# A change to a kernel

A Trainium2 kernel in raw Bass. Each change is traced through the code before it is run; then its result is given, and at the end why.

## The inputs

From the reference program:

~~~python
kernel_name = 'mk_adj_ffn_d1_adj_r2_70d53b'
~~~

The reference program's inputs, by name, type and shape:

~~~text
x: float32 [16, 512, 128]
adj: float32 [16, 512, 512]
L0_gnn_w_se: float32 [3, 128]
L0_gnn_b_se: float32 [3]
L0_gnn_conv1_w: float32 [128, 128, 1]
L0_gnn_bn1_g: float32 [128]
L0_gnn_bn1_b: float32 [128]
L0_gnn_bn1_m: float32 [128]
L0_gnn_bn1_v: float32 [128]
L0_gnn_conv2_w: float32 [128, 128, 17]
L0_gnn_bn2_g: float32 [128]
L0_gnn_bn2_b: float32 [128]
L0_gnn_bn2_m: float32 [128]
L0_gnn_bn2_v: float32 [128]
L0_gnn_w_msg: float32 [128, 128]
L0_gnn_b_msg: float32 [128]
L0_gnn_w_ih: float32 [384, 256]
L0_gnn_b_ih: float32 [384]
L0_gnn_w_hh: float32 [384, 128]
L0_gnn_b_hh: float32 [384]
L0_ffn_gamma: float32 [128]
L0_ffn_beta: float32 [128]
L0_ffn_Wr: float32 [128, 8]
L0_ffn_br: float32 [8]
L0_ffn_W1: float32 [8, 128, 256]
L0_ffn_b1: float32 [8, 256]
L0_ffn_W2: float32 [8, 256, 128]
L0_ffn_b2: float32 [8, 128]
~~~

## The kernel

This version passes the check below. Parts that the changes do not touch are left out, as marked.

~~~python
from contextlib import ExitStack
import numpy as np
import concourse.bass as bass
from concourse import mybir
F32 = mybir.dt.float32
F32R = mybir.dt.float32r
U32 = mybir.dt.uint32
I32 = mybir.dt.int32
ALU = mybir.AluOpType
ACT = mybir.ActivationFunctionType
AX = mybir.AxisListType
P = 128
GRAPHS = 16
# ... lines 14 to 20 left out
EXPERTS = 8
HALVES = 2
TOP = 2
EPS = 1e-5
TILE = 256
TT = TILE // P
SLOTS = 4
FIRST = 5
RING = 2 * SLOTS
DENSE = 2
ROUTED = GRAPHS - DENSE
TILES = ROUTED * NODES * TOP // TILE + EXPERTS - 1
STREAMED = SLOTS * (GRAPHS - FIRST)
LAST = TILES - STREAMED
# ... lines 35 to 41 left out
TAKEN = SLOTS * TILE
# ... lines 43 to 48 left out
CONV_A = 3
# ... lines 50 to 52 left out
IH = CONV_B + TAPS_B
HH = IH + 6
CONV_S = HH + 3
# ... lines 56 to 68 stand in the diff
C_DU = C_TRI + P
C_DV = C_DU + 1
C_IOTA = C_DV + 1
C_BASE = C_IOTA + EXPERTS + 1
C_START = C_BASE + EXPERTS
C_TID = C_START + EXPERTS
# ... lines 75 to 85 stand in the diff
ROOT_MAGIC = 0x5F3759DF
ROUTER_GAP = 3
ROUTER_PRE = 12
# ... lines 89 to 96 left out
def constants():
    c = np.zeros((P, CCOLS), np.float32)
# ... lines 99 to 107 left out
    c[:, C_BASE:C_BASE + EXPERTS] = np.arange(EXPERTS) * REGION
    c[:, C_START:C_START + EXPERTS] = np.arange(EXPERTS) * REGION // P
    c[:, C_TID:C_TID + NT] = np.arange(P)[:, None] + P * np.arange(NT) - NODES
# ... lines 111 to 116 stand in the diff
    r[:, R_ID] = (TOKENS + np.arange(LAST * TILE)).astype(np.uint32).view(np.float32)
    return r
def gnn_moe(nc, x, adj_t, weights, vectors, consts, pads, routed, w_all, out):
# ... lines 120 to 122 left out
    with ExitStack() as ctx:
        def sb(name, shape, dt=F32):
            return ctx.enter_context(nc.sbuf_tensor(name, shape, dt))
        def bank(name):
            return ctx.enter_context(nc.psum_tensor(name, [P, 512], F32))
        def sem(name):
            return ctx.enter_context(nc.semaphore(name))
        with ExitStack() as early:
# ... lines 131 to 133 left out
            gates_raw = once("gates_raw", [P, 9 * P])
            w1_raw = once("w1_raw", [P, 16 * P])
            w_s = once("w_s", [P, EXPERTS, XCOLS], F32R)
# ... lines 137 to 143 stand in the diff
        ge = [sb(f"ge{i}", [P, HALVES, TILE]) for i in range(2)]
        pick_w = [sb(f"pick_w{i}", [P, TT, EXPERTS]) for i in range(4)]
        own_w = [sb(f"own_w{i}", [P, TT]) for i in range(4)]
# ... lines 147 to 153 stand in the diff
        dv = sb("dv", [P, 10])
        cst = sb("cst", [P, CCOLS])
        tri_r = sb("tri_r", [P, P], F32R)
# ... lines 157 to 195 left out
        x1_d = [sb(f"x1_d{i}", [P, NT, P]) for i in range(DENSE - 1)] + [x1]
        w_d = [sb(f"w_d{i}", [P, NT, EXPERTS]) for i in range(DENSE)]
        rows = [sb(f"row{i}", [P, NT, ROW]) for i in range(2)]
# ... lines 199 to 213 left out
        y_last = [tile[:, t, h * TILE:(h + 1) * TILE].rearrange("p (t d) -> p t d", t=TT)
                  for tile in (adj, ex) for t in range(NT) for h in range(NODES // TILE)]
        y_last += [x_ln[:, t:t + TT, :] for t in range(0, NT, TT)]
        y_last += [gh[:, 0:TILE].rearrange("p (t d) -> p t d", t=TT)]
        ids = sb("ids", [P, LAST, TT], U32)
# ... lines 219 to 247 left out
        LOGITS, RANKS, COUNTS = C2[:, 0:32], C2[:, 32:64], C2[:, 64:64 + EXPERTS]
        XT, HID, YO = (H1, G2), (H0, G0), (Y, G1)
        w_loaded, w_hi_done, w_lo_done = (
            {name: sem(f"{what}_{name}") for name in parts} for what in ("w_loaded", "w_hi", "w_lo"))
        vec_loaded, ident_loaded, cst_loaded = sem("vec_loaded"), sem("ident_loaded"), sem("cst_loaded")
        conv_summed = sem("conv_summed")
        zeroed, rows_set, ones_set, half_set = sem("zeroed"), sem("rows_set"), sem("ones_set"), sem("half_set")
        dv_step, dv_pow = sem("dv_step"), sem("dv_pow")
        w1_loaded, w2_loaded, w1_hi, w12_ready, w12_stored = map(
            sem, ("w1_loaded", "w2_loaded", "w1_hi", "w12_ready", "w12_stored"))
        beta_set, pe_br, br_set, pe_b1, b1_set = map(sem, ("beta_set", "pe_br", "br_set", "pe_b1", "b1_set"))
        pads_stored, add_begun = sem("pads_stored"), sem("add_begun")
        x_ln_loaded, x_res_loaded, adj_loaded, out_set = map(
            sem, ("x_ln_loaded", "x_res_loaded", "adj_loaded", "out_set"))
        rows_out = [sem(f"rows_out{i}") for i in range(2)]
        pe_xnT, pe_xT, pe_conv1, pe_s, pe_msg, pe_router, pe_dist, pe_rank, pe_conv2, pe_msgT = map(
            sem, ("pe_xnT", "pe_xT", "pe_conv1", "pe_s", "pe_msg", "pe_router", "pe_dist", "pe_rank",
                  "pe_conv2", "pe_msgT"))
        pe_conv_s = sem("pe_conv_s")
        pe_nmp, pe_r, pe_z, pe_hn, pe_n, pe_outT = map(sem, ("pe_nmp", "pe_r", "pe_z", "pe_hn", "pe_n", "pe_outT"))
        xnT_f32, xlT_f32, h1_f32, s_f32, msg_f32, msg_done, gap_tanh, uv_hi, exp_done = map(
            sem, ("xnT_f32", "xlT_f32", "h1_f32", "s_f32", "msg_f32", "msg_done", "gap_tanh", "uv_hi", "exp_done"))
        both_f32, xc_hi, nmp_hi, r_tanh, z_tanh, gh_f32, n_tanh = map(
            sem, ("both_f32", "xc_hi", "nmp_hi", "r_tanh", "z_tanh", "gh_f32", "n_tanh"))
        ln1_step, xl_ready, ln2_step, nb_done, xn_ready, x1_ready, rstd = map(
            sem, ("ln1_step", "xl_ready", "ln2_step", "nb_done", "xn_ready", "x1_ready", "rstd"))
        xlT_hi, xlT_split, odd_hi, odd_split = map(sem, ("xlT_hi", "xlT_split", "odd_hi", "odd_split"))
        rt_step, uv_split, a_prod, xc_pre, xc_split = map(
            sem, ("rt_step", "uv_split", "a_prod", "xc_pre", "xc_split"))
        diff_f32, diff_hi, diff_split = map(sem, ("diff_f32", "diff_hi", "diff_split"))
        nmp_split, gate_step, gru_step, xc_base = map(sem, ("nmp_split", "gate_step", "gru_step", "xc_base"))
        root_step = sem("root_step")
        tab_step, xd_hi, xd_split = map(sem, ("tab_step", "xd_hi", "xd_split"))
# ... lines 281 to 289 stand in the diff
            return w_lo[:, block * P:block * P + width]
        def is_graph(g, n):
            return isinstance(g, int) and g == n
        def flat(tile):
            return tile[:, :, :].rearrange("p t d -> p (t d)")
        def tile_of(g, j):
            n = SLOTS * (g - FIRST) + j
            return n, n % RING, 16 * (n // RING + 1)
        def x1_of(d):
            return x1 if d < ROUTED else x1_d[d - ROUTED]
        def router_first(d):
            return ROUTER_STEPS * min(d, ROUTED) + DENSE_STEPS * max(0, d - ROUTED)
        def last_items():
            dense = [(q, e, u, k) for k, (e, graphs) in enumerate(DENSE_LOADS) for q in graphs
                     for u in range(NODES // TILE)]
            m, n, k = STREAMED, STREAMED, FRONT
# ... lines 306 to 308 left out
            while n < STREAMED + LAST or k < len(dense):
                if n < STREAMED + LAST:
                    yield m, n, n % RING, 16 * (n // RING + 1)
                    m, n = m + 1, n + 1
                if n > STREAMED + SPACED or n == STREAMED + LAST:
# ... lines 314 to 316 left out
        items = list(last_items())
        number = {item[1]: item[0] for item in items if len(item) == 4}
        def bank_set(m):
            return 0 if m < STREAMED else m % 2
        def is_tile(item):
            return len(item) == 4
        def last_of_load(k):
            return max(item[0] for item in items if not is_tile(item) and item[4] == k)
        def loads_in_order():
            at = [(last_of_load(k - DENSE_BUFFERS), 1, k) for k in range(DENSE_BUFFERS, len(DENSE_LOADS))]
            at += [(number.get(n - AHEAD, STREAMED), 0, n) for n in range(STREAMED, STREAMED + LAST)]
            return [entry[1:] for entry in sorted(at)]
        def run(iteration):
            for g in range(GRAPHS):
                iteration(g, tail=g > 0, more=g < GRAPHS - 1, moe=g >= FIRST)
        block = ctx.enter_context(nc.Block())
        @block.sync
        def _(sp):
            def load(name):
                first, blocks, raw = parts[name]
                sp.dma_start(raw, weights[:, first * P:(first + blocks) * P]).then_inc(w_loaded[name], 16)
            sp.dma_start(x_ln[:], x_v[0]).then_inc(x_ln_loaded, 16)
            sp.dma_start(vec[:], vectors).then_inc(vec_loaded, 16)
            sp.dma_start(cst[:, 0:P], consts[:, 0:P]).then_inc(ident_loaded, 16)
            for name in ("first", "conv_a", "conv_b"):
                load(name)
            sp.dma_start(cst[:, P:], consts[:, P:]).then_inc(cst_loaded, 16)
            sp.dma_start(adj[:], adj_v[0]).then_inc(adj_loaded, 16)
            load("gates")
            sp.wait_ge(xl_ready, 1)
            sp.dma_start(x_ln[:], x_v[1]).then_inc(x_ln_loaded, 16)
# ... lines 348 to 353 stand in the diff
                sp.dma_start(xt[j][:], routed[bass.ds(at, TILE), :].rearrange("(t p) c -> p t c", p=P)).then_inc(
                    xt_in[j], 16)
                sp.dma_start(w_t[j][:].bitcast(F32), w_all[bass.ds(e, 1), :, :].rearrange("e p h -> p (e h)")).then_inc(
                    w_in[j], 16)
            def choice(table, i):
                at = sp.value_load(t_start[table][0:1, i:i + 1], min_val=0, max_val=DUMMY + (LAST - 1) * TILE)
                e = sp.value_load(t_expert[table][0:1, i:i + 1], min_val=0, max_val=EXPERTS - 1)
                return at, e
# ... lines 362 to 368 stand in the diff
            def iteration(g, tail, more, moe):
                d = g - 1
                def batch_load(of, j):
                    n, slot, loads = tile_of(of, j)
                    if n >= RING:
                        sp.wait_ge(added, 16 * TT * (n - RING + 1))
                    tile_loads(slot, *chosen[j])
                if g == 1:
                    sp.wait_ge(w12_ready, 2)
                    sp.dma_start(w_all.rearrange("e p h -> p e h"), w_s[:].bitcast(F32)).then_inc(w12_stored, 16)
                if moe:
                    sp.wait_ge(gru_step, 3 * d + 3)
                    batch_load(g, 2)
                if tail:
                    sp.wait_ge(x1_ready, d + 1)
                    if moe:
# ... lines 385 to 410 left out
            for k in range(DENSE_BUFFERS):
                dense_loads(k)
            sp.wait_ge(tab_step, TAB_STEPS * (ROUTED - 1 - TAB_FIRST) + LAST_STEPS)
            for e in range(EXPERTS):
                at = sp.value_load(t_pad[0:1, e:e + 1], min_val=e * REGION, max_val=e * REGION + TOKENS)
                sp.dma_start(routed[bass.ds(at, TILE), :], pads[0:TILE, :]).then_inc(pads_stored, 16)
# ... lines 417 to 419 left out
            def last_loads(n):
                at, e = choice(2, n - STREAMED)
                if n < STREAMED + LANDED:
                    sp.wait_ge(added, 16 * TT * (n - LANDED + 1))
                else:
# ... lines 425 to 431 stand in the diff
                if is_dense:
                    dense_loads(i)
                else:
                    last_loads(i)
            for q in range(DENSE):
                sp.wait_ge(y_done, max(item[0] for item in items if not is_tile(item) and item[1] == q) + 1)
                sp.dma_start(out_v[ROUTED + q], x1_d[q][:]).then_inc(out_set, 16)
            sp.wait_ge(out_set, 16 * (GRAPHS + 1))
            sp.wait_ge(added, 16 * TT * (STREAMED + LAST))
        @block.tensor
        def _(pe):
            ident = cst[:, C_ID:C_ID + P]
# ... lines 444 to 447 left out
            def transposes(psum, tile):
                for t in range(NT):
                    last = pe.transpose(psum[:, t * P:(t + 1) * P], tile[:, t * P:(t + 1) * P], ident)
                return last
            def row_transposes(psum, tile, blocks):
                for t in range(blocks):
                    last = pe.transpose(psum[:, t * P:(t + 1) * P], tile[:, t, 0:P], ident)
                return last
            def conv_sum(a, b):
                for i in range(a, b):
                    w = CONV_S + i if i < TAPS_B else CONV_A + i
                    last = product(C2[:, 0:HALF], w, cv_h[:, 2, i:i + HALF], cv_l[:, 2, i:i + HALF],
                                   start=(i == 0), stop=(i == TAPS_A - 1))
                if b == TAPS_A:
                    last.then_inc(pe_conv_s, 1)
            def conv_diff(a, b):
                for k in range(a, b):
                    h, i = divmod(k, TAPS_A)
                    last = product(C2[:, h * HALF:(h + 1) * HALF], CONV_A + k, cv_h[:, h, i:i + HALF],
                                   cv_l[:, h, i:i + HALF], start=(i == 0), stop=(k in (TAPS_A - 1, TAPS - 1)))
                if b == TAPS:
                    last.then_inc(pe_conv2, 1)
            def dist(j):
                pe.matmul(DIST[j][:], u_s[:, j * P:(j + 1) * P], v_s[:], start=True, stop=True).then_inc(pe_dist, 1)
            def turn(n, j, loads, s=0, free=1):
                pe.wait_ge(xt_in[j], loads)
                if n > 0:
                    pe.wait_ge(xT_split, n + 1 - free)
                row_transposes(XT[s], xt[j], TT).then_inc(pe_xtT, 1)
            def hidden_products(psum, w, x_h, x_l):
                for h in range(HALVES):
                    half = psum[:, h * TILE:(h + 1) * TILE]
                    pe.matmul(half, w[:, h * P:(h + 1) * P], x_h, start=True, stop=False)
                    pe.matmul(half, w[:, h * P:(h + 1) * P], x_l, start=False, stop=False)
                    last = pe.matmul(half, w[:, (2 + h) * P:(3 + h) * P], x_h, start=False, stop=True)
                last.then_inc(pe_h, 1)
            def hidden(n, j, loads, m=None):
                m = n if m is None else m
                pe.wait_ge(xT_split, n + 1)
                pe.wait_ge(w_in[j], loads)
                if m > 0:
                    pe.wait_ge(gelu_done, m if m <= STREAMED else m - 1)
                hidden_products(HID[bank_set(m)], w_t[j], xT_h[n % 2][:], xT_l[n % 2][:])
            def dense_hidden(m, q, e, u, k):
                pe.wait_ge(xd_split, q + 1)
                pe.wait_ge(wd_in[k % DENSE_BUFFERS], 16 * (k // DENSE_BUFFERS + 1))
                pe.wait_ge(gelu_done, m - 1)
# ... lines 495 to 513 stand in the diff
                    pe.wait_ge(nmp_split, g)
                product(G0[:], CONV1, xlT_h[:], xlT_l[:]).then_inc(pe_conv1, 1)
            def head(g):
                if not is_graph(g, 0):
                    pe.wait_ge(r_tanh, g)
                product(G2[:], SE, xlT_h[:], xlT_l[:]).then_inc(pe_s, 1)
                if not is_graph(g, 0):
                    pe.wait_ge(z_tanh, g)
                product(G1[:], MSG, xlT_h[:], xlT_l[:]).then_inc(pe_msg, 1)
            def iteration(g, tail, more, moe):
                d = g - 1
                def tile_a(j):
                    if moe:
# ... lines 527 to 537 stand in the diff
                        last = pe.matmul(H0[:, n:n + 1], w1_raw[:, n * P:(n + 1) * P], vec[:, V_BETA:V_BETA + 1],
                                         start=True, stop=True)
                    last.then_inc(pe_b1, 1)
                tile_a(0)
                if is_graph(g, 0):
# ... lines 543 to 556 left out
                if is_graph(g, 0):
# ... lines 558 to 561 left out
                if is_graph(g, 0):
                    pe.wait_ge(rows_set, 1)
                if is_graph(g, 1):
# ... lines 565 to 581 left out
                if is_graph(g, 0):
# ... lines 583 to 593 left out
                if tail:
                    pe.wait_ge(xnT_f32, d + 1)
                    pe.wait_ge(xc_pre, g + 1)
                    for t in range(NT):
                        last = pe.matmul(LOGITS[:, t * EXPERTS:(t + 1) * EXPERTS], xnT[:, t * P:(t + 1) * P], wr_g[:],
                                         start=True, stop=True)
                    last.then_inc(pe_router, 1)
                pe.wait_ge(gh_f32, g + 1)
                for j in range(NT):
                    pe.wait_ge(a_prod, NT * g + j + 1)
                    last = pe.matmul(G0[:], msg_t[:, j, :], ex[:, j, :], start=(j == 0), stop=(j == NT - 1))
                last.then_inc(pe_nmp, 1)
# ... lines 606 to 636 left out
            pe.matmul(H0[:, 16:16 + EXPERTS], beta_b[:], vec[:, V_WR:V_WR + EXPERTS], start=True,
# ... lines 638 to 645 left out
            idle(IDLE_CONV)
            run(iteration)
            g = GRAPHS - 1
# ... lines 649 to 655 stand in the diff
                if 0 <= i + 1 < len(items):
                    if is_tile(items[i + 1]):
                        m, n, j, loads = items[i + 1]
# ... lines 659 to 668 stand in the diff
                if i == AT_SUM:
                    pe.wait_ge(gru_step, 3 * g + 3)
                    transposes(M, gr).then_inc(pe_outT, 1)
# ... lines 672 to 674 left out
                if i == AT_ROUTE:
                    pe.wait_ge(xnT_f32, g + 1)
                    for t in range(NT):
                        last = pe.matmul(M[:, t * EXPERTS:(t + 1) * EXPERTS], xnT[:, t * P:(t + 1) * P], wr_g[:],
                                         start=True, stop=True)
                    last.then_inc(pe_router, 1)
        @block.scalar
        def _(act):
# ... lines 683 to 689 left out
            def turned(n, s=0, before=None):
                act.wait_ge(pe_xtT, n + 1)
                if n >= 2:
                    act.wait_ge(pe_h, n - 1 if before is None else before + 1)
                nc.scalar.copy(xT_h[n % 2][:], XT[s][:, 0:TILE]).then_inc(xT_hi, 1)
            def gelu(m, w):
                act.wait_ge(pe_h, m + 1)
                if m >= 2:
                    act.wait_ge(pe_y, m - 1)
                for h in range(HALVES):
# ... lines 700 to 711 stand in the diff
                    act.wait_ge(rows_out[d % 2], 16 * NT * TOP * (d // 2))
                else:
                    act.wait_ge(zeroed, 3)
                for t in range(NT):
                    last = nc.scalar.activation(rows[d % 2][:, t, 0:P], x1_of(d)[:, t, :], ACT.Identity, scale=rs[:, t:t + 1],
                                                bias=nb[:, t:t + 1])
                last.then_inc(xn_ready, 1)
# ... lines 719 to 724 left out
            def first(g):
                act.wait_ge(pe_conv1, g + 1)
                if not is_graph(g, 0):
                    act.wait_ge(diff_split, g)
                nc.scalar.activation(h1[:, PAD:PAD + NODES], G0[:], ACT.Relu, scale=dv[:, D_SC1:D_SC1 + 1],
                                     bias=dv[:, D_BI1:D_BI1 + 1]).then_inc(h1_f32, 1)
            def iteration(g, tail, more, moe):
                d = g - 1
                def tile_turned(j):
                    if (moe and (j < SLOTS or more)) or (g == FIRST - 1 and j == SLOTS):
                        turned(tile_of(g, j)[0])
                def tile_gelu(j):
                    if moe:
# ... lines 738 to 752 stand in the diff
                nc.scalar.copy(v_s[96:P, :], s_f[96:P, :]).then_inc(uv_hi, 1)
                tile_gelu(0)
                tile_turned(1)
                act.wait_ge(pe_msg, g + 1)
                nc.scalar.activation(msg_f, G1[:], ACT.Relu, bias=vec[:, V_BM:V_BM + 1]).then_inc(msg_f32, 1)
# ... lines 758 to 761 left out
                if is_graph(g, 0):
                    w_hi_part("gates")
                act.wait_ge(pe_conv_s, g + 1)
                if tail:
# ... lines 766 to 772 stand in the diff
                    act.wait_ge(pe_dist, NT * g + j + 1)
                    nc.scalar.activation(ex[:, j, :], DIST[j][:], ACT.Exp, scale=2.0).then_inc(exp_done, 1)
                if is_graph(g, 0):
                    act.wait_ge(w1_loaded, 16)
                    nc.scalar.activation(w_s[:, :, 0:2 * P], w1_raw[:].rearrange("p (e h) -> p e h", e=EXPERTS),
                                         ACT.Copy, scale=vec[:, V_GAMMA:V_GAMMA + 1]).then_inc(w1_hi, 1)
                tile_gelu(1)
# ... lines 780 to 786 stand in the diff
                act.wait_ge(pe_hn, g + 1)
                nc.scalar.activation(gh[:], G0[:], ACT.Identity, scale=0.5,
                                     bias=dv[:, D_N:D_N + 1]).then_inc(gh_f32, 1)
                if more:
                    turned_hi(g + 1)
                act.wait_ge(xc_pre, g + 1)
                nc.scalar.activation(xc_h[:], xc[:], ACT.Relu).then_inc(xc_hi, 1)
                tile_gelu(2)
# ... lines 795 to 801 stand in the diff
                nc.scalar.activation(tr[:], G2[:], ACT.Tanh, scale=0.5,
                                     bias=dv[:, D_R:D_R + 1]).then_inc(r_tanh, 1)
                act.wait_ge(pe_z, g + 1)
                nc.scalar.activation(tz[:], G1[:], ACT.Tanh, scale=0.5,
                                     bias=dv[:, D_Z:D_Z + 1]).then_inc(z_tanh, 1)
# ... lines 807 to 811 left out
                nc.scalar.activation(nn[:], tr[:], ACT.Tanh, bias=vec[:, V_IH + 2:V_IH + 3]).then_inc(n_tanh, 1)
# ... lines 813 to 818 left out
            first(0)
            w_hi_part("conv_s")
# ... lines 821 to 827 stand in the diff
                    turned(n, bank_set(m), number[n - 2] if n - 2 in number else n - 2)
                if i + 1 >= 0 and i + 1 < len(items):
                    item = items[i + 1]
                    if is_tile(item):
                        act.wait_ge(w_in[item[2]], item[3])
                        gelu(item[0], w_t[item[2]])
# ... lines 834 to 842 stand in the diff
                    act.wait_ge(pe_xnT, d + 1)
                    act.wait_ge(xd_split, DENSE - 1)
# ... lines 845 to 848 left out
        def _(pool):
            def add(n):
                j = n % RING
                pool.wait_ge(y_done, n + 1)
                if n > 0:
                    pool.wait_ge(added, 16 * TT * n)
                for t in range(TT):
                    nc.gpsimd.indirect_dma_start(
                        out=out, out_offset=bass.IndirectOffsetOnAxis(
                            ap=xt[j][:, t, R_ID:R_ID + 1].bitcast(U32), axis=0),
                        in_=y_t[j][:, t, :], in_offset=None, compute_op=ALU.add).then_inc(added, 16)
            run_starts = []
            def load_starts(a, b):
                for i in range(a, b):
                    run_starts.append(pool.value_load(t_run[0:1, i:i + 1], min_val=16 * TT * STREAMED,
                                                      max_val=16 * TT * (STREAMED + LAST)))
            def last_add(n, m):
                i = n - STREAMED
                pool.wait_ge(y_done, m + 1)
                pool.wait_ge(added, run_starts[i])
                pool.nop().then_inc(add_begun, 1)
                for t in range(TT):
                    nc.gpsimd.indirect_dma_start(
                        out=out, out_offset=bass.IndirectOffsetOnAxis(ap=ids[:, i, t:t + 1], axis=0),
                        in_=y_last[i][:, t, :], in_offset=None, compute_op=ALU.add).then_inc(added, 16)
            def iteration(g, tail, more, moe):
                d = g - 1
                def tile_add(j):
                    n = tile_of(g, 0)[0] + j
                    if moe and n >= 0:
# ... lines 879 to 884 left out
                if moe:
# ... lines 886 to 914 left out
            add(STREAMED - 1)
            pool.wait_ge(out_set, 16 * (ROUTED + 1))
            pool.wait_ge(pads_stored, 16 * (EXPERTS + 3))
            for item in items:
                if is_tile(item):
                    last_add(item[1], item[0])
        @block.vector
        def _(dve):
            def w_lo_part(name):
                first, blocks, raw = parts[name]
                cols = slice(first * P, (first + blocks) * P)
                dve.wait_ge(w_hi_done[name], 1)
                nc.vector.tensor_tensor(w_lo[:, cols], raw, w_hi[:, cols].bitcast(F32),
                                        ALU.subtract).then_inc(w_lo_done[name], 1)
            def split(src, dst_h, dst_l, hi_done, lo_done, g):
                nc.vector.tensor_copy(dst_h, src).then_inc(hi_done, 1)
                dve.wait_ge(hi_done, g + 1)
                nc.vector.tensor_tensor(dst_l, src, dst_h.bitcast(F32), ALU.subtract).then_inc(lo_done, 1)
            def stack(tile, src, pattern, a=0, b=P):
                return nc.vector.scalar_tensor_tensor(out=tile[a:b, :], in0=tile[a:b, :].bitcast(F32),
                                                      scalar=cst[a:b, pattern:pattern + 1], in1=src[a:b, :],
# ... lines 936 to 949 left out
            def statistics(src, which, step, g, scale, bias):
                for t in range(NT):
                    last = nc.vector.bn_stats(st[:, which, t, :], src[:, t, :])
                last.then_inc(step, 1)
                dve.wait_ge(step, 3 * g + 1)
                carry_wait()
                for t in range(NT):
                    last = nc.vector.bn_aggr(mv[:, which, t, :], st[:, which, t, :])
                last.then_inc(step, 1)
# ... lines 959 to 991 left out
            def normalize_x(graph):
                if graph == 0:
                    dve.wait_ge(rstd, 1)
                for t in range(NT):
                    last = nc.vector.tensor_scalar(xl[:, t, :], x_ln[:, t, :], mv[:, 1, t, 0:1],
                                                   rs[:, NT + t:NT + t + 1], ALU.subtract, ALU.mult)
                last.then_inc(xl_ready, 1)
            def split_lo(graph):
                dve.wait_ge(xlT_hi, graph + 1)
                nc.vector.tensor_tensor(xlT_l[:], M[:], xlT_h[:].bitcast(F32), ALU.subtract).then_inc(xlT_split, 1)
            def router_steps(d):
# ... lines 1003 to 1008 left out
                def choose(logits=LOGITS):
# ... lines 1010 to 1013 left out
                    for t in range(NT):
                        last = nc.vector.max(top[:, t, :], lg[:, t, :])
                    step(last)
                    step(nc.vector.tensor_tensor(gap[:], top[:, :, 0], top[:, :, 1], ALU.subtract), wait=False)
                    assert done[0] == ROUTER_GAP
                    for t in range(NT):
                        last = nc.vector.max_index(top_i[:, t, :], top[:, t, :], lg[:, t, :])
# ... lines 1021 to 1066 left out
            def table_steps(d, tiles, table):
# ... lines 1068 to 1078 left out
                def count():
                    step(nc.vector.tensor_scalar(t_c[:], COUNTS[0:1, :], float(TILE - 1) if every else 0.0, None,
                                                 ALU.add), wait=False)
                def tables(beside):
# ... lines 1083 to 1086 left out
                    steps = cst[0:1, C_STEP:C_STEP + tiles]
                    oh, ends = t_oh[:, 0:tiles, :], t_le[:, 0:tiles, :]
                    if every:
                        step(nc.vector.tensor_scalar(t_pad[:], t_c[:], -float(TILE - 1), None, ALU.add), wait=False)
                    step(nc.vector.tensor_scalar(t_q[:], t_c[:], -TILE, None, ALU.bitwise_and), beside=beside)
                    step(nc.vector.tensor_tensor(t_a[:], t_q[:], t_d[:], ALU.subtract), beside=beside)
                    step(nc.vector.tensor_tensor(t_tri[:], cst[0:1, C_TRI8:C_TRI8 + 64].rearrange(
                        "p (e f) -> p e f", f=EXPERTS), over(t_a[:], 1, [1, EXPERTS, EXPERTS]), ALU.mult), beside=beside)
                    step(nc.vector.tensor_reduce(t_cum[:], t_tri[:], AX.X, ALU.add), beside=beside)
                    step(nc.vector.tensor_tensor(t_z[:, 0:EXPERTS], t_q[:], t_cum[:], ALU.subtract), wait=False)
# ... lines 1097 to 1100 left out
                    step(nc.vector.tensor_tensor(oh, over(cst[0:1, C_IOTA:C_IOTA + EXPERTS + 1], 1, s_e1),
                                                 over(t_e[:, 0:tiles], 2, s_e1), ALU.is_equal), beside=beside)
                    if every:
                        step(nc.vector.tensor_tensor(t_f[:, 0:EXPERTS], t_cum[:], t_a[:], ALU.subtract), wait=False)
# ... lines 1105 to 1107 left out
                        step(nc.vector.tensor_scalar(t_run[:], t_r[:], 16 * TT / TILE, float(16 * TT * STREAMED), ALU.mult,
# ... lines 1109 to 1117 left out
                    step(nc.vector.tensor_tensor(t_tk[:], t_mc[:, 1:], t_mc[:, 0:EXPERTS], ALU.subtract), beside=beside)
# ... lines 1119 to 1128 left out
            def tile_lo(n, s=0):
                dve.wait_ge(xT_hi, n + 1)
                nc.vector.tensor_tensor(xT_l[n % 2][:], XT[s][:, 0:TILE], xT_h[n % 2][:].bitcast(F32),
                                        ALU.subtract).then_inc(xT_split, 1)
            def own_weight(n, j, loads):
                dve.wait_ge(w_in[j], loads)
                dve.wait_ge(xt_in[j], loads)
                nc.vector.tensor_tensor(pick_w[n % 4][:], xt[j][:, :, R_W:R_W + EXPERTS],
                                        over(w_t[j][:, X_OH:X_OH + EXPERTS].bitcast(F32), 1, [P, TT, EXPERTS]),
                                        ALU.mult).then_inc(own_step, 1)
                dve.wait_ge(own_step, n + 1)
                nc.vector.tensor_reduce(own_w[n % 4][:], pick_w[n % 4][:], AX.X, ALU.add).then_inc(own_done, 1)
            def take_places(n, j, loads):
                dve.wait_ge(xt_in[j], loads)
                nc.vector.tensor_copy(ids[:, n - STREAMED, :], xt[j][:, :, R_ID].bitcast(U32))
# ... lines 1144 to 1152 stand in the diff
                    dve.wait_ge(xn_ready, ROUTED + q + 1)
# ... lines 1154 to 1164 stand in the diff
                dve.wait_ge(xnT_f32, ROUTED + q + 1)
                nc.vector.tensor_copy(xd_h[q][:], xnT[:]).then_inc(xd_hi, 1)
                dve.wait_ge(xd_hi, q + 1)
                nc.vector.tensor_tensor(xd_l[q][:], xnT[:], xd_h[q][:].bitcast(F32), ALU.subtract).then_inc(xd_split, 1)
# ... lines 1169 to 1185 left out
            def differences(g):
                nc.vector.tensor_tensor(diff[:, 0, :], h1[:, 0:PADDED:2], h1[:, 1:PADDED:2], ALU.subtract)
                nc.vector.tensor_tensor(diff[:, 1, :], h1[:, 2:PADDED + 2:2], h1[:, 1:PADDED:2],
                                    ALU.subtract).then_inc(diff_f32, 1)
                dve.wait_ge(diff_f32, g + 1)
                split(diff[:], cv_h[:, 0:2, :], cv_l[:, 0:2, :], diff_hi, diff_split, g)
            def iteration(g, tail, more, moe):
# ... lines 1193 to 1197 left out
                if is_graph(g, 1):
                    dve.wait_ge(w1_hi, 1)
                    nc.vector.scalar_tensor_tensor(
                        out=w_s[:, :, 2 * P:4 * P], in0=w1_raw[:].rearrange("p (e h) -> p e h", e=EXPERTS),
                        scalar=vec[:, V_GAMMA:V_GAMMA + 1], in1=w_s[:, :, 0:2 * P].bitcast(F32), op0=ALU.mult,
                        op1=ALU.subtract).then_inc(w12_ready, 1)
                    dve.wait_ge(w2_loaded, 16)
                    dve.wait_ge(pe_b1, 1)
                    nc.vector.tensor_tensor(w_s[:, :, X_B1:X_B1 + HALVES].bitcast(F32),
# ... lines 1207 to 1213 stand in the diff
                def tile_split(j):
                    if (moe and (j < SLOTS or more)) or (g == FIRST - 1 and j == SLOTS):
                        tile_lo(tile_of(g, j)[0])
                def tile_own(j):
                    if moe:
                        own_weight(*tile_of(g, j))
                def tile_weigh(j):
                    n = tile_of(g, 0)[0] + j
                    if moe and n >= 0:
                        weigh(n)
                tile_split(1)
                if is_graph(g, 0):
                    dve.wait_ge(cst_loaded, 16)
                operands_lo(g)
                if is_graph(g, 0):
# ... lines 1229 to 1257 left out
                nc.vector.tensor_tensor(pairs, xlT[:].rearrange("p (m h) -> p m h", h=2),
                                        both.unsqueeze(2).broadcast_to([P, HALF, 2]), ALU.add).then_inc(xc_base, 1)
# ... lines 1260 to 1264 left out
                if more and not is_graph(g, GRAPHS - 2):
# ... lines 1266 to 1270 left out
                nc.vector.scalar_tensor_tensor(out=xc_l[:], in0=xc[:], scalar=0.0, in1=xc_h[:].bitcast(F32),
                                               op0=ALU.max, op1=ALU.subtract).then_inc(xc_split, 1)
# ... lines 1273 to 1277 left out
                nc.vector.tensor_tensor(nm_l, G0[:], nm_h.bitcast(F32), ALU.subtract).then_inc(nmp_split, 1)
# ... lines 1279 to 1305 left out
                nc.vector.tensor_tensor(gr[:], gr[:], tz[:], ALU.subtract).then_inc(gru_step, 1)
# ... lines 1307 to 1316 left out
            nc.vector.tensor_scalar(dv[:, D_P1:D_P2 + 1], vec[:, V_V1:V_V2 + 1], EPS, None, ALU.add).then_inc(dv_step, 1)
            statistics_x(0)
            nc.vector.tensor_tensor(dv[:, D_R:D_Z + 1], vec[:, V_IH:V_IH + 2], vec[:, V_HH:V_HH + 2],
                                    ALU.add).then_inc(dv_step, 1)
            nc.vector.tensor_copy(beta_b[:], vec[:, V_BETA:V_BETA + 1].broadcast_to([P, P])).then_inc(beta_set, 1)
            nc.vector.tensor_scalar(wr_g[:], vec[:, V_WR:V_WR + EXPERTS], vec[:, V_GAMMA:V_GAMMA + 1], None,
                                    ALU.mult).then_inc(beta_set, 1)
            nc.vector.tensor_scalar(dv[:, D_N:D_N + 1], vec[:, V_HH + 2:V_HH + 3], 0.5, None,
# ... lines 1325 to 1330 left out
            nc.vector.tensor_tensor(dv[:, D_SC1:D_SC2 + 1], vec[:, V_G1:V_G2 + 1], dv[:, D_P1:D_P2 + 1],
                                    ALU.mult).then_inc(dv_step, 1)
            dve.wait_ge(dv_step, 4)
            nc.vector.tensor_tensor(dv[:, D_BI1:D_BI2 + 1], vec[:, V_M1:V_M2 + 1], dv[:, D_SC1:D_SC2 + 1],
                                    ALU.mult).then_inc(dv_step, 1)
            dve.wait_ge(dv_step, 5)
            nc.vector.tensor_tensor(dv[:, D_BI1:D_BI2 + 1], vec[:, V_B1:V_B2 + 1], dv[:, D_BI1:D_BI2 + 1],
                                    ALU.subtract).then_inc(dv_step, 1)
# ... lines 1339 to 1354 left out
            for i in range(-2, len(items) + 1):
                if i + 2 < len(items) and is_tile(items[i + 2]):
                    m, n, j, loads = items[i + 2]
                    tile_lo(n, bank_set(m))
                    take_places(n, j, loads)
                    own_weight(n, j, loads)
                if i >= 1:
                    item = items[i - 1]
                    if is_tile(item):
                        weigh(item[1], item[0])
                    else:
                        half = (item[1], item[3])
                        dense_weigh(*item, sums.get(half))
                        sums[half] = item[0]
# ... lines 1369 to 1384 left out
def kernel(**inputs):
    import concourse.bacc as bacc
    from concourse.bass_utils import run_bass_kernel_spmd
    a = {k: np.asarray(v) for k, v in inputs.items()}
    g = {k.removeprefix("L0_gnn_"): v for k, v in a.items()}
    e = {k.removeprefix("L0_ffn_"): v for k, v in a.items()}
# ... lines 1391 to 1393 left out
    for row in S_ROWS:
        w[:, SE * P + row:SE * P + row + SPACE] = g["w_se"].T
    put(CONV1, g["conv1_w"][:, :, 0].T)
    put(MSG, g["w_msg"].T)
    for tap in range(TAPS):
        put((CONV_B if tap % 2 else CONV_A) + tap // 2, g["conv2_w"][:, :, tap].T)
    for gate in range(3):
        rows = slice(gate * P, (gate + 1) * P)
        put(IH + gate, g["w_ih"][rows, 0:P].T)
        put(IH + 3 + gate, g["w_ih"][rows, P:2 * P].T)
        put(HH + gate, g["w_hh"][rows].T)
    for n in range(EXPERTS):
        for h in range(HALVES):
# ... lines 1407 to 1412 stand in the diff
        v[:, col] = g[name]
    for gate in range(3):
# ... lines 1415 to 1418 left out
    for row in S_ROWS:
        v[row:row + SPACE, V_SE] = g["b_se"]
    for n in range(EXPERTS):
        for h in range(HALVES):
            v[:, V_EB1 + 2 * n + h] = e["b1"][n, h * P:(h + 1) * P]
# ... lines 1424 to 1430 stand in the diff
        "weights": w,
        "vectors": v,
# ... lines 1433 to 1436 left out
    args = [nc.dram_tensor(n, t.shape, F32, kind="ExternalInput").ap() for n, t in arrays.items()]
    routed = nc.dram_tensor("routed", (DUMMY + LAST * TILE, ROW), F32, kind="Internal").ap()
    w_all = nc.dram_tensor("w_all", (EXPERTS, P, XCOLS), F32, kind="Internal").ap()
    out = nc.dram_tensor("out", (TOKENS + LAST * TILE, P), F32, kind="ExternalOutput").ap()
    gnn_moe(nc, *args, routed, w_all, out)
    result = run_bass_kernel_spmd(nc, [arrays], core_ids=[0])
    return result.results[0]["out"][0:TOKENS].reshape(a["x"].shape)
~~~

## The check

Each version is built for the chip and then run in the instruction-level simulator with its race detector on. The run must end, and the outputs must be finite and agree with the reference within bounds. A version can fail by a data race, a semaphore race, a deadlock, NaN or inf, wrong values, a read of memory that it has not written, or a refusal by the build. The simulator fills memory that was never written with NaN and refuses most reads of bytes that still belong to an earlier tile.

## Change 1, to the kernel above

~~~diff
--- before.py
+++ after.py
@@ -56,13 +56,14 @@
 SPLIT_BLOCKS = CONV_S + TAPS_B
 W1 = HH + 3
 W2 = W1 + 16
-BLOCKS = W2 + 16
+B2_ROWS = W2 + 16
+BLOCKS = B2_ROWS + 1
 WCOLS = BLOCKS * P
 HALF = NODES // 2
 PADDED = NODES + 2 * PAD
 (V_G1, V_G2, V_V1, V_V2, V_B1, V_B2, V_M1, V_M2, V_IH, V_HH, V_GAMMA, V_BETA, V_SE, V_EB1, V_BR, V_BM,
- V_WR, V_EB2) = (0, 1, 2, 3, 4, 5, 6, 7, 8, 11, 14, 15, 16, 17, 33, 33 + EXPERTS, 34 + EXPERTS, 34 + 2 * EXPERTS)
-VCOLS = V_EB2 + EXPERTS
+ V_WR) = (0, 1, 2, 3, 4, 5, 6, 7, 8, 11, 14, 15, 16, 17, 33, 33 + EXPERTS, 34 + EXPERTS)
+VCOLS = V_WR + EXPERTS
 D_SC1, D_SC2, D_BI1, D_BI2, D_R, D_Z, D_P1, D_P2, D_N = range(9)
 C_ID = 0
 C_TRI = C_ID + P
@@ -75,11 +76,13 @@
 C_STEP = C_TID + NT
 C_TRI8 = C_STEP + LAST
 C_OH = C_TRI8 + EXPERTS * EXPERTS
-CCOLS = C_OH + EXPERTS * EXPERTS
+C_SEL = C_OH + EXPERTS * EXPERTS
+CCOLS = C_SEL + EXPERTS
+B2_LO = 32
 X_W2 = 4 * P
 X_B1 = X_W2 + 2 * P
-X_B2 = X_B1 + HALVES
-X_OH = X_B2 + 1
+X_SEL = X_B1 + HALVES
+X_OH = X_SEL + 1
 XCOLS = X_B1 + 16
 DENSE_BUFFERS = 3
 ROOT_STEPS = 3
@@ -111,6 +114,8 @@
     c[:, C_STEP:C_STEP + LAST] = np.arange(LAST) * TILE
     c[:, C_TRI8:C_TRI8 + 64] = np.tril(np.ones((8, 8))).reshape(-1)
     c[:, C_OH:C_OH + 64] = np.eye(8).reshape(-1)
+    for e in range(EXPERTS):
+        c[[e, B2_LO + e], C_SEL + e] = 1.0
     return c
 def pad_rows():
     r = np.zeros((LAST * TILE, ROW), np.float32)
@@ -137,7 +142,6 @@
             beta_b = once("beta_b", [P, P])
         xt = [sb(f"xt{i}", [P, TT, ROW]) for i in range(RING)]
         w_t = [sb(f"w_t{i}", [P, XCOLS], F32R) for i in range(RING)]
-        yT = [sb(f"yT{i}", [P, TILE]) for i in range(2)]
         y_t = [sb(f"y_t{i}", [P, TT, P]) for i in range(RING)]
         xT_h = [sb(f"xT_h{i}", [P, TILE], F32R) for i in range(2)]
         xT_l = [sb(f"xT_l{i}", [P, TILE], F32R) for i in range(2)]
@@ -147,7 +151,9 @@
         wd = [sb(f"wd{i}", [P, XCOLS], F32R) for i in range(DENSE_BUFFERS)]
         xd_h = [sb(f"xd_h{i}", [P, NODES], F32R) for i in range(DENSE)]
         xd_l = [sb(f"xd_l{i}", [P, NODES], F32R) for i in range(DENSE)]
-        late_end = sb("late_end", [P, 512])
+        late_end = sb("late_end", [P, 1024])
+        b2_raw = sb("b2_raw", [P, P])
+        b2_r = sb("b2_r", [P, TT, P], F32R)
         w_hi = sb("w_hi", [P, SPLIT_BLOCKS * P], F32R)
         w_lo = sb("w_lo", [P, SPLIT_BLOCKS * P], F32R)
         vec = sb("vec", [P, VCOLS])
@@ -281,9 +287,9 @@
         wd_in = [sem(f"wd_in{i}") for i in range(DENSE_BUFFERS)]
         xt_in = [sem(f"xt_in{i}") for i in range(RING)]
         w_in = [sem(f"w_in{i}") for i in range(RING)]
-        pe_xtT, xT_hi, xT_split, pe_h, gelu_done, pe_y, yT_done, pe_yT, own_step, own_done, y_done, added = map(
-            sem, ("pe_xtT", "xT_hi", "xT_split", "pe_h", "gelu_done", "pe_y", "yT_done", "pe_yT", "own_step",
-                  "own_done", "y_done", "added"))
+        pe_xtT, xT_hi, xT_split, pe_h, gelu_done, pe_y, own_step, own_done, y_done, added = map(
+            sem, ("pe_xtT", "xT_hi", "xT_split", "pe_h", "gelu_done", "pe_y", "own_step", "own_done", "y_done", "added"))
+        b2_loaded, b2_step = sem("b2_loaded"), sem("b2_step")
         def hi(block, width=P):
             return w_hi[:, block * P:block * P + width]
         def lo(block, width=P):
@@ -348,6 +354,7 @@
             sp.dma_start(w1_raw[:], weights[:, W1 * P:(W1 + 16) * P]).then_inc(w1_loaded, 16)
             sp.dma_start(w_s[:, :, X_W2:X_W2 + 2 * P].bitcast(F32),
                          weights[:, W2 * P:(W2 + 16) * P].rearrange("p (e h) -> p e h", e=EXPERTS)).then_inc(w2_loaded, 16)
+            sp.dma_start(b2_raw[:], weights[:, B2_ROWS * P:(B2_ROWS + 1) * P]).then_inc(b2_loaded, 16)
             sp.dma_start(routed[DUMMY:DUMMY + TAKEN, :], pads[0:TAKEN, :]).then_inc(pads_stored, 16)
             sp.dma_start(out[TOKENS:TOKENS + TAKEN, :], pads[0:TAKEN, 0:P]).then_inc(out_set, 16)
             def tile_loads(j, at, e):
@@ -362,7 +369,6 @@
             def dense_loads(k):
                 if k >= DENSE_BUFFERS:
                     sp.wait_ge(pe_y, last_of_load(k - DENSE_BUFFERS) + 1)
-                    sp.wait_ge(yT_done, last_of_load(k - DENSE_BUFFERS) + 1)
                 e = DENSE_LOADS[k][0]
                 sp.dma_start(wd[k % DENSE_BUFFERS][:].bitcast(F32), w_all[e, :, :]).then_inc(
                     wd_in[k % DENSE_BUFFERS], 16)
@@ -425,7 +431,6 @@
                     sp.wait_ge(add_begun, n - LANDED - STREAMED + 1)
                 if n >= STREAMED + RING:
                     sp.wait_ge(pe_y, number[n - RING] + 1)
-                    sp.wait_ge(yT_done, number[n - RING] + 1)
                     sp.wait_ge(own_done, n - RING + 1)
                 tile_loads(n % RING, at, e)
             for is_dense, i in loads_in_order():
@@ -495,19 +500,18 @@
                 cols = slice(u * TILE, (u + 1) * TILE)
                 hidden_products(HID[bank_set(m)], wd[k % DENSE_BUFFERS], xd_h[q][:, cols], xd_l[q][:, cols])
             def second(m, w):
+                rows_of = YO[bank_set(m)][:, 0:TILE]
                 pe.wait_ge(gelu_done, m + 1)
                 if m > 0:
                     pe.wait_ge(y_done, m if m <= STREAMED else m - 1)
-                for h in range(HALVES):
-                    last = pe.matmul(YO[bank_set(m)][:, 0:TILE], w[:, X_W2 + h * P:X_W2 + (h + 1) * P].bitcast(F32),
-                                     ge[m % 2][:, h, :], start=(h == 0), stop=(h == HALVES - 1))
+                pe.matmul(rows_of, w[:, X_SEL:X_SEL + 1].broadcast_to([P, P]), b2_r[:, :, :].rearrange("p t d -> p (t d)"),
+                          start=True, stop=False)
+                for t in range(TT):
+                    for h in range(HALVES):
+                        last = pe.matmul(rows_of[:, t * P:(t + 1) * P], ge[m % 2][:, h, t * P:(t + 1) * P],
+                                         w[:, X_W2 + h * P:X_W2 + (h + 1) * P].bitcast(F32), start=False,
+                                         stop=(t == TT - 1 and h == HALVES - 1))
                 last.then_inc(pe_y, 1)
-            def back(m):
-                pe.wait_ge(yT_done, m + 1)
-                for t in range(TT):
-                    last = pe.transpose(YO[bank_set(m)][:, TILE + t * P:TILE + (t + 1) * P],
-                                        yT[m % 2][:, t * P:(t + 1) * P], ident)
-                last.then_inc(pe_yT, 1)
             def first(g):
                 pe.wait_ge(xlT_split, g + 1)
                 if not is_graph(g, 0):
@@ -527,11 +531,11 @@
                         hidden(*tile_of(g, j))
                     if (moe and (j < SLOTS - 1 or more)) or (g == FIRST - 1 and j == SLOTS - 1):
                         turn(*tile_of(g, j + 1))
-                    if moe and not is_graph(tile_of(g, j)[0], 0):
-                        back(tile_of(g, j)[0] - 1)
                 def tile_b(j):
                     if moe:
                         second(tile_of(g, j)[0], w_t[tile_of(g, j)[1]])
+                if is_graph(g, 2):
+                    pe.wait_ge(b2_step, 2)
                 if is_graph(g, 1):
                     pe.wait_ge(w1_loaded, 16)
                     for n in range(16):
@@ -649,7 +653,7 @@
             pe.wait_ge(nmp_split, GRAPHS)
             pe.wait_ge(r_tanh, GRAPHS)
             pe.wait_ge(z_tanh, GRAPHS)
-            for i in range(-2, len(items) + 1):
+            for i in range(-2, len(items)):
                 if i + 2 < len(items) and is_tile(items[i + 2]):
                     m, n, j, loads = items[i + 2]
                     turn(n, j, loads, bank_set(m), 1 + (n > STREAMED))
@@ -659,10 +663,6 @@
                         hidden(n, j, loads, m)
                     else:
                         dense_hidden(*items[i + 1])
-                if i == -1:
-                    back(STREAMED - 1)
-                if 0 <= i - 1:
-                    back(items[i - 1][0])
                 if 0 <= i < len(items):
                     item = items[i]
                     second(item[0], w_t[item[2]] if is_tile(item) else wd[item[4] % DENSE_BUFFERS])
@@ -700,12 +700,6 @@
                     last = nc.scalar.activation(ge[m % 2][:, h, :], HID[bank_set(m)][:, h * TILE:(h + 1) * TILE], ACT.Gelu,
                                                 bias=w[:, X_B1 + h:X_B1 + h + 1].bitcast(F32))
                 last.then_inc(gelu_done, 1)
-            def results(m, w):
-                act.wait_ge(pe_y, m + 1)
-                if m >= 2:
-                    act.wait_ge(pe_yT, m - 1)
-                nc.scalar.activation(yT[m % 2][:], YO[bank_set(m)][:, 0:TILE], ACT.Identity,
-                                     bias=w[:, X_B2:X_B2 + 1].bitcast(F32)).then_inc(yT_done, 1)
             def normalized_rows(d):
                 act.wait_ge(nb_done, d + 1)
                 if d > 1:
@@ -738,15 +732,10 @@
                         n, slot, loads = tile_of(g, j)
                         act.wait_ge(w_in[slot], loads)
                         gelu(n, w_t[slot])
-                def tile_results(j):
-                    n = tile_of(g, 0)[0] + j
-                    if moe and n >= 0:
-                        results(n, w_t[n % RING])
                 act.wait_ge(pe_s, g + 1)
                 nc.scalar.activation(s_f[0:64, :], G2[0:64, :], ACT.Identity, bias=vec[0:64, V_SE:V_SE + 1])
                 nc.scalar.activation(s_f[64:P, :], G2[64:P, :], ACT.Square,
                                      bias=vec[64:P, V_SE:V_SE + 1]).then_inc(s_f32, 1)
-                tile_results(-1)
                 act.wait_ge(s_f32, g + 1)
                 nc.scalar.copy(u_s[0:96, :], s_f[0:96, :])
                 nc.scalar.copy(v_s[0:64, :], s_f[0:64, :])
@@ -766,7 +755,6 @@
                     act.wait_ge(gru_step, 3 * d + 3)
                 nc.scalar.activation(both, C2[:, 0:HALF], ACT.Identity, scale=dv[:, D_SC2:D_SC2 + 1],
                                      bias=dv[:, D_BI2:D_BI2 + 1]).then_inc(both_f32, 1)
-                tile_results(0)
                 act.wait_ge(pe_msgT, g + 1)
                 nc.scalar.copy(flat(msg_t), M[:]).then_inc(msg_done, 1)
                 for j in range(NT):
@@ -780,7 +768,6 @@
                 tile_turned(2)
                 if tail:
                     normalized_rows(d)
-                tile_results(1)
                 if tail:
                     act.wait_ge(pe_xnT, d + 1)
                     nc.scalar.copy(xnT[:], G0[:]).then_inc(xnT_f32, 1)
@@ -795,7 +782,6 @@
                 tile_turned(3)
                 act.wait_ge(pe_nmp, g + 1)
                 nc.scalar.copy(nm_h, G0[:]).then_inc(nmp_hi, 1)
-                tile_results(2)
                 if tail:
                     gap_weights(d)
                 act.wait_ge(pe_r, g + 1)
@@ -821,7 +807,6 @@
             w_hi_part("conv_b")
             run(iteration)
             d = GRAPHS - 1
-            results(STREAMED - 1, w_t[(STREAMED - 1) % RING])
             for i in range(-2, len(items)):
                 if i + 2 < len(items) and is_tile(items[i + 2]):
                     m, n, j, loads = items[i + 2]
@@ -834,9 +819,6 @@
                     else:
                         act.wait_ge(wd_in[item[4] % DENSE_BUFFERS], 16 * (item[4] // DENSE_BUFFERS + 1))
                         gelu(item[0], wd[item[4] % DENSE_BUFFERS])
-                if i >= 0:
-                    item = items[i]
-                    results(item[0], w_t[item[2]] if is_tile(item) else wd[item[4] % DENSE_BUFFERS])
                 if i == AT_ROWS:
                     normalized_rows(d)
                 if i == AT_NORM:
@@ -1144,9 +1126,9 @@
             def weigh(n, m=None):
                 m = n if m is None else m
                 y = y_t[n % RING][:] if n < STREAMED else y_last[n - STREAMED]
-                dve.wait_ge(pe_yT, m + 1)
+                dve.wait_ge(pe_y, m + 1)
                 dve.wait_ge(own_done, n + 1)
-                nc.vector.tensor_tensor(y, YO[bank_set(m)][:, TILE:2 * TILE].rearrange("p (t d) -> p t d", t=TT),
+                nc.vector.tensor_tensor(y, YO[bank_set(m)][:, 0:TILE].rearrange("p (t d) -> p t d", t=TT),
                                         over(own_w[n % 4][:], 2, [P, TT, P]), ALU.mult).then_inc(y_done, 1)
             def dense_weigh(m, q, e, u, k, before):
                 if before is None:
@@ -1154,11 +1136,11 @@
                     dve.wait_ge(rt_step, router_first(ROUTED + q + 1))
                 else:
                     dve.wait_ge(y_done, before + 1)
-                dve.wait_ge(pe_yT, m + 1)
+                dve.wait_ge(pe_y, m + 1)
                 for i in range(TT):
                     t = u * TT + i
                     last = nc.vector.scalar_tensor_tensor(
-                        out=x1_d[q][:, t, :], in0=YO[bank_set(m)][:, TILE + i * P:TILE + (i + 1) * P],
+                        out=x1_d[q][:, t, :], in0=YO[bank_set(m)][:, i * P:(i + 1) * P],
                         scalar=w_d[q][:, t, e:e + 1], in1=x1_d[q][:, t, :], op0=ALU.mult, op1=ALU.add)
                 last.then_inc(y_done, 1)
             def dense_split(q):
@@ -1207,7 +1189,13 @@
                                             H0[:, 0:16].rearrange("p (e h) -> p e h", h=HALVES),
                                             vec[:, V_EB1:V_EB1 + 16].rearrange("p (e h) -> p e h", h=HALVES),
                                             ALU.add).then_inc(b1_set, 1)
-                    nc.vector.tensor_copy(w_s[:, :, X_B2].bitcast(F32), vec[:, V_EB2:V_EB2 + EXPERTS])
+                    nc.vector.tensor_copy(w_s[:, :, X_SEL].bitcast(F32), cst[:, C_SEL:C_SEL + EXPERTS])
+                    dve.wait_ge(b2_loaded, 16)
+                    nc.vector.tensor_copy(b2_r[:], b2_raw[:].unsqueeze(1).broadcast_to([P, TT, P])).then_inc(b2_step, 1)
+                    dve.wait_ge(b2_step, 1)
+                    low = slice(B2_LO, 2 * B2_LO)
+                    nc.vector.tensor_tensor(b2_r[low, :, :], b2_raw[low, :].unsqueeze(1).broadcast_to([B2_LO, TT, P]),
+                                            b2_r[low, :, :].bitcast(F32), ALU.subtract).then_inc(b2_step, 1)
                     nc.vector.tensor_copy(w_s[:, :, X_OH:X_OH + EXPERTS].bitcast(F32),
                                           cst[:, C_OH:C_OH + 64].rearrange("p (e f) -> p e f", f=EXPERTS))
                     nc.vector.memset(w_s[:, :, X_OH + EXPERTS:].bitcast(F32), 0.0).then_inc(w12_ready, 1)
@@ -1407,6 +1395,8 @@
             half = slice(h * P, (h + 1) * P)
             put(W1 + 2 * n + h, e["W1"][n][:, half])
             put(W2 + 2 * n + h, e["W2"][n][half, :])
+    for row in (0, B2_LO):
+        w[row:row + EXPERTS, B2_ROWS * P:(B2_ROWS + 1) * P] = e["b2"]
     v = np.zeros((P, VCOLS), np.float32)
     for col, name in ((V_G1, "bn1_g"), (V_G2, "bn2_g"), (V_V1, "bn1_v"), (V_V2, "bn2_v"), (V_B1, "bn1_b"),
                       (V_B2, "bn2_b"), (V_M1, "bn1_m"), (V_M2, "bn2_m")):
@@ -1424,7 +1414,6 @@
     v[:, V_BR:V_BR + EXPERTS] = e["br"]
     v[:, V_BM] = g["b_msg"]
     v[:, V_WR:V_WR + EXPERTS] = e["Wr"]
-    v[:, V_EB2:V_EB2 + EXPERTS] = e["b2"].T
     arrays = {
         "x": np.ascontiguousarray(a["x"]),
         "adj_t": np.ascontiguousarray(a["adj"].transpose(0, 2, 1)),
~~~

### Trace

1. Hunks in order.
- Constants: weight block `B2_ROWS`; `V_EB2` leaves `vec`; `C_SEL` adds 8 columns to `cst`; `X_B2` becomes `X_SEL`.
- `constants()` sets ones at rows e and 32+e.
- SBUF: `yT` (2 x 256 columns) goes, `late_end` grows by 512 columns, `b2_raw` and `b2_r` are new.
- Semaphores: `yT_done`, `pe_yT` out; `b2_loaded`, `b2_step` in.
- SP: a load of `b2_raw`; two `yT_done` waits go.
- PE: `second` writes token rows after a bias product; `back` goes; a `b2_step` wait arrives; the last loop is one trip shorter.
- ACT: `results` and its calls go.
- DVE: `weigh` and `dense_weigh` wait on `pe_y` and read columns 0:256; setup of SEL and `b2_r`.
- Host: b2 goes into `w` twice and leaves `v`.

2. Column layout. `X_SEL` = `X_B1`+2, `X_OH` = `X_B1`+3, one-hot to `X_B1`+11, memset from there to `X_B1`+16 = XCOLS. Every `w_s` column is still written. The SEL copy precedes the memset that raises `w12_ready`, as the one-hot copy does, on a strict FIFO engine. `cst_loaded` was awaited by DVE at graph 0, so `C_SEL` is present.

3. Space. Losing `yT` frees 2 x 1 KiB; `late_end` adds 2 KiB, so everything from `w_hi` on keeps its distance past the early region. `b2_raw` (512 B) and `b2_r` (1024 B) come after `late_end`, outside the early overlay. `vec` loses 32 B and `cst` gains 32 B. Net growth is 1536 B. The total cannot be formed.

4. Does the 2 KiB downward shift of `y_t`, `xT_h`, `ge`, `pick_w` and the rest put a live early tensor under a first write? Tile work depends on loads of `w_all`, which is filled by the `w_s` store counted in `w12_stored`, and starts around graph 4. The early tensors have their printed uses at graphs 0 and 1. The wait on `w12_stored` is in omitted lines, but tile loads already needed it for `w_all`. Nothing printed makes the shifted buffers earlier than that.

5. Mathematics of `second`. Matmul gives lhsT.T @ rhs. Stationary `ge[:, h, t*P:...]` is [hidden half, 128 tokens]; moving W2 is [hidden half, 128 d], since the host puts `e["W2"][n][half, :]`. Result: tokens on partitions, d on columns, at `t*P`. The token layout agrees with `row_transposes`, which puts row (t, p) at column t*128+p. Both operands are viewed as F32, both with K = 128.

6. Bias. Stationary is column SEL broadcast to 128, moving is `b2_r` [128, 256]. Each output row is b2_r[e] + b2_r[32+e]. Row e holds b2 rounded to F32R. Rows 32..63: `b2_raw[low] - b2_r[low]`, and the host also puts b2 at rows 32..39, so row 32+e is the remainder. The sum is b2 nearly in fp32. Rows with selector zero must be finite: all 128 rows of `b2_raw` are DMA-loaded from `w`, whose allocation is omitted; the `SE` block likewise relies on its unfilled parts. The low slice starts at partition 32 for all operands, one quadrant.

7. Operand legality. The selector is F32R like the other `w_t` columns used in `hidden_products`, also arriving through a bitcast DMA; 1.0 and 0.0 survive rounding. `b2_r` is written as F32R by DVE. A step of zero in the stationary's column direction: the Trainium skill's PSUM page faults non-contiguous PSUM patterns only for speed, and this is an SBUF read with partitions stepped in dim 0. A builder objection to it is not visible.

8. Accumulation. The bias product has start=True on columns 0:256 (1024 B, one bank), clearing the bank's bits and then setting them for 256 columns. Four following products, start=False, add at 0:128 twice and 128:256 twice. Does the missing stop on columns 0:128 matter? The Trainium skill's "PSUM" page says `last_mm` has no observable effect, and no second start happens in that bank before the read. The values stand.

9. Order of `b2_r`. The SP load raises `b2_loaded` by 16; DVE waits, copies (b2_step 1), waits 1, subtracts (b2_step 2). PE waits 2 at graph 2; the first `second` is at graph 5. DVE reaches this after `pe_b1`, issued by PE in graph 1, before its graph 2 wait. No cycle, no missing edge.

10. Bank reuse. Streamed, m = 0: no wait beyond gelu. m = 1 waits `y_done` >= 1, so `weigh(0)` has read bank Y. m = 43 waits 43. m = 44 (STREAMED = 4*11 = 44) waits 44, bank Y. m = 45 waits 44, bank G1, whose graph reader is closed by `z_tanh` >= GRAPHS. m = 46 waits 45, meaning item 44 was weighed, same bank Y. The last m waits m-1, covering m-2. DVE reads only after `pe_y` >= m+1, incremented by the last matmul; matmuls complete in program order. No PE/DVE overlap in a bank, and ACT no longer touches these banks.

11. `ge` reuse: `gelu(m)` waits `pe_y` >= m-1, so `second(m-2)` has finished; unchanged and adequate even with `ge` stationary.

12. Removed SP waits. A reload of `w_t` needs PE, ACT and DVE readers finished. `pe_y` at that item implies its `gelu_done`, hence the ACT bias read; `own_done` covers DVE; the SEL read is PE. For `wd`, `pe_y` of the load's last item covers PE and gelu, and DVE does not read `wd`. The streamed path waits `added`, which follows `y_done`, which follows both `pe_y` and `own_done`.

13. Does something lean on the transitive ACT progress of `pe_yT`? Graphs 1 to 4 run the tail code with no `results` at all, so its ordering is carried by other semaphores. In the last phase, `dense_weigh` waits `xn_ready` explicitly, `tile_lo` waits `xT_hi`, the xnT copy waits `xd_split`. `weigh` into `y_last` (adj, ex, x_ln, gh) follows `pe_y` >= 45, after every graph PE product; its ACT-written members were consumed by DVE after `exp_done` and `gh_f32`. `y_t[n%8]` follows `added` through the `w_in` wait. Nothing is left uncovered.

14. Liveness. DVE now needs only `pe_y`, an ancestor of the old `pe_yT`, so every new wait is weaker. PE's loop ends at `len(items)-1`, where `second` of the last item runs; DVE at i = len(items) weighs it and waits `pe_y` of that item, which arrives. Final `y_done` waits are met.

15. Leftover names: no printed use of `yT`, `X_B2`, `V_EB2`, `pe_yT` or `back` remains. `dense_weigh` reads `i*P`, matching step 5, with per-token scalars in `w_d`.

16. The riskiest new access is the broadcast selector against `b2_r`; `pe.wait_ge(b2_step, 2)` and the `w_in` wait in `hidden` (for `wd`, the `wd_in` wait in `dense_hidden`) close it for order. The remaining doubt is the zero-step stationary and the unsummed 1.5 KiB. The forecast is a pass.

Verdict before the run: it passes the check (chance of passing: 84 in 100).

### Result

The version passed the check. It also gave the right result on a Trainium2 chip.

## Why change 1 passed

A near version failed with a data race:

~~~text
RaceCondition: Single-core race (core 0)
WRITE(w_s) without proper synchronization with prior op WRITE(b2_raw) that updates b2_loaded to 16, but this WRITE only waited on b2_loaded >= 0. The prior op is SDMA packets on HWDGE queue of SP (qSPDynamicHW) engines 0,1,2,3,4,5,6,7,8,9,10,11,12,13,14,15 (#12 on engine 0).
Prior Instruction I-65 :  SP DMACopy out=[dt.float32@b2_raw_set:[[128, 128], [1, 128]]] in=[dt.float32@weights_set+7808:[[7936, 128], [1, 128]]] queue=qSPDynamicHW mode=Copy oob_is_err=True cce_op=AluOpType.bypass single_packet=False ant_dge_precooked=True  update:S[b2_loaded]+=16
[cut]
~~~

From that version to this one:

~~~diff
--- before.py
+++ after.py
@@ -143,6 +143,4 @@
         xt = [sb(f"xt{i}", [P, TT, ROW]) for i in range(RING)]
         w_t = [sb(f"w_t{i}", [P, XCOLS], F32R) for i in range(RING)]
-        b2_raw = sb("b2_raw", [P, P])
-        b2_r = sb("b2_r", [P, TT, P], F32R)
         y_t = [sb(f"y_t{i}", [P, TT, P]) for i in range(RING)]
         xT_h = [sb(f"xT_h{i}", [P, TILE], F32R) for i in range(2)]
@@ -154,5 +152,7 @@
         xd_h = [sb(f"xd_h{i}", [P, NODES], F32R) for i in range(DENSE)]
         xd_l = [sb(f"xd_l{i}", [P, NODES], F32R) for i in range(DENSE)]
-        late_end = sb("late_end", [P, 512])
+        late_end = sb("late_end", [P, 1024])
+        b2_raw = sb("b2_raw", [P, P])
+        b2_r = sb("b2_r", [P, TT, P], F32R)
         w_hi = sb("w_hi", [P, SPLIT_BLOCKS * P], F32R)
         w_lo = sb("w_lo", [P, SPLIT_BLOCKS * P], F32R)
~~~

The easiest place to break is the address of the two new buffers. `early` is a separate `ExitStack`. The message shows that later buffers can reuse its bytes, since it pairs a write of `b2_raw` with a write of `w_s`, allocated by `once` there.

In the near version `b2_raw` and `b2_r` stood after `w_t`, inside the reused region. SP's load into `b2_raw` raises only `b2_loaded`, and the `w_s` write had waited on `b2_loaded >= 0`. That write is likely the ACT activation ending in `.then_inc(w1_hi, 1)` or the DVE product after `dve.wait_ge(w1_hi, 1)`; both precede `dve.wait_ge(b2_loaded, 16)`. The message does not name the instruction.

This version allocates both after `late_end = sb("late_end", [P, 1024])`. Removing `yT` pulls later buffers down by 2048 B per partition, and widening `late_end` by 512 fp32 columns restores that, so the new buffers start where `w_hi` started before, past the reused bytes. The rule, taken from the message, is that an SP load's write and a later engine write of the same bytes need an ordering wait even under different names. Late tile buffers may overlap because their use comes after SP's wait on `w12_stored`, raised by the store of `w_s` to `w_all`; the `b2_raw` load comes at setup.

For use, `dve.wait_ge(b2_loaded, 16)` and `pe.wait_ge(b2_step, 2)` order load, split and bias product.

The trace in hindsight. Step 3 decided it, with "outside the early overlay"; the allocations inside `early` are partly left out, so it inferred the boundary from `late_end`.

Step 3 is false in "everything from `w_hi` on keeps its distance": `w_hi` moves up 512 + 1024 = 1536 B. What stays is the end of `late_end`, by -2048 + 2048.

Step 7 is false in "only for speed": the PSUM page also says a stepped output of a 1- or 2-byte transpose lands at other addresses.

Step 10 is false in "ACT no longer touches these banks": ACT still reads `G1` in every graph, for `msg_f` and for `tz`. Only its tile reads in `results` are gone, and `z_tanh` covers the last graph read, as the step says.

Step 14 is false in "every new wait is weaker": `b2_loaded` 16, `b2_step` 1 and `b2_step` 2 are new waits with no predecessor; step 9 covers them.

Steps 4 and 13 lean on left-out lines. The result settles the zero-step stationary operand, the finite filler rows and the space doubt, in simulator and on chip.

To carry over. When a change adds a buffer that is loaded at setup in a kernel that reuses early buffers' bytes, check where its allocation line falls, and whether removed buffers pull later ones down into the reused bytes; a wait on the buffer's own load does not order writes to another name at the same bytes that come before that wait.
